# A change to a kernel

A Trainium2 kernel in raw Bass. Each change is traced through the code before it is run; then its result is given, and at the end why.

## The inputs

From the reference program:

~~~python
kernel_name = 'mk_cond_resid_d1_seqx_r8_9592f3'
_drawn_inputs = setup_inputs
def setup_inputs(seed: int=0):
    np.random.seed(seed)
    _w = jnp.asarray
    def _rec_inputs():
        import jax
        import jax.numpy as jnp
        _rk = jax.random.key(seed)
        x = -0.000125 + 0.9999 * jax.random.normal(jax.random.fold_in(_rk, 1), (64, 32, 512), jnp.float32)
        _lenS = 32 - jax.random.randint(jax.random.fold_in(_rk, 7), (64,), 0, max(1, 32 // 4) + 1, jnp.int32)
        _lenS2 = 32 - jax.random.randint(jax.random.fold_in(_rk, 8), (64,), 0, max(1, 32 // 4) + 1, jnp.int32)
        itok_B_0_7 = jax.random.randint(jax.random.fold_in(_rk, 11), (64,), 0, 8, jnp.int32)
        return (x, itok_B_0_7)
    x, itok_B_0_7 = _rec_inputs()
    def _L0_cond_setup():
        import jax, jax.numpy as jnp
        import numpy as np
        TOP_K = 2
        LANG_BIAS = 5.0
        SCALING = 32.0 / 16.0
        LANGUAGE_PAD_ID = -1
        key = jax.random.key(seed)
        ks = jax.random.split(key, 6)
        B, T, D, O, E, R = (4, 256, 512, 512, 8, 16)
        x = jax.random.normal(ks[0], (B, T, D), dtype=jnp.float32)
        language_ids = jax.random.randint(ks[1], (B,), 0, E).astype(jnp.int64)
        W = jax.random.normal(ks[2], (O, D), dtype=jnp.float32) * (1.0 / np.sqrt(D))
        Wr = jax.random.normal(ks[3], (E, D), dtype=jnp.float32) * (1.0 / np.sqrt(D))
        A = jax.random.normal(ks[4], (E, R, D), dtype=jnp.float32) * (1.0 / np.sqrt(D))
        Bm = jax.random.normal(ks[5], (O, R), dtype=jnp.float32) * 0.0
        Bm = jnp.broadcast_to(Bm, (E, O, R)) + jax.random.normal(ks[5], (E, O, R), dtype=jnp.float32) * 0.02
        return {'x': x, 'language_ids': language_ids, 'W': W, 'Wr': Wr, 'A': A, 'B': Bm}
    _L0_cond_all = _L0_cond_setup()
    _L0_cond_in = {k: v for k, v in _L0_cond_all.items() if k in ('W', 'Wr', 'A', 'B')}
    del _L0_cond_all
    return {'x': x, 'itok_B_0_7': itok_B_0_7, 'L0_cond_W': _L0_cond_in['W'], 'L0_cond_Wr': _L0_cond_in['Wr'], 'L0_cond_A': _L0_cond_in['A'], 'L0_cond_B': _L0_cond_in['B']}
def setup_inputs(seed=0):
    import zlib
    import numpy as np
    out = dict(_drawn_inputs(seed))
    spreads = {}
    factors = {'L0_cond_Wr': 5.002}
    for name, (base, spread) in spreads.items():
        noise = np.random.default_rng([zlib.crc32(name.encode()), seed]).standard_normal(out[name].shape)
        drawn = base * np.exp(spread * noise) if base else spread * noise
        out[name] = jnp.asarray(drawn.astype(out[name].dtype))
    for name, factor in factors.items():
        out[name] = (out[name] * factor).astype(out[name].dtype)
    return out
~~~

## The kernel

This version passes the check below.

~~~python
import concourse.bass as bass
from concourse import mybir
from contextlib import ExitStack
FP32 = mybir.dt.float32
FP32R = mybir.dt.float32r
BF16 = mybir.dt.bfloat16
I32 = mybir.dt.int32
U32 = mybir.dt.uint32
ALU = mybir.AluOpType
ACT = mybir.ActivationFunctionType
P = 128
SEQS, SEQ_LEN, D = 64, 32, 512
O = 512
E, R = 8, 16
TOKENS = SEQS * SEQ_LEN
TILES = TOKENS // P
KC = D // P
BANK = 512
ER = E * R
BASE = O // 2
REST = O - BASE
HEADS = REST + ER + E
SLOTS = 4
BATCH = 3
SQUARE = 32
PAIRS = 6
X_LOADS = {3: (6, 3), 5: (9, 3), 7: (12, 4)}
LANG_BIAS = 5.0
SCALING = 2.0
WARM_UP = 7
WIDTH = HEADS + BASE
FIRST = (0, 1)
FIRST_X = len(FIRST) * P
IDS = 4
MOVED = range(1, 14)
LAG = 3
def cond_resid_program(nc: bass.Bass, first: bass.AP, xT: bass.AP, x: bass.AP,
                       b: bass.AP, gh_blocks: bass.AP, out: bass.AP):
    ctx = ExitStack()
    with ctx:
        def sb(name, shape, dt=FP32):
            return ctx.enter_context(nc.sbuf_tensor(name, shape, dt))
        def ps(name):
            return ctx.enter_context(nc.psum_tensor(name, [P, BANK], FP32))
        def sem(name):
            return ctx.enter_context(nc.semaphore(name))
        first_sb = sb("first_sb", [P, KC, FIRST_X + IDS + WIDTH])
        xT_sb = sb("xT_sb", [P, TILES - len(FIRST), KC * P])
        x_sb = sb("x_sb", [P, TILES, D])
        out_sb = sb("out_sb", [P, TILES, O])
        w_hi = sb("w_hi", [P, KC, WIDTH], FP32R)
        w_lo = sb("w_lo", [P, KC, WIDTH], FP32R)
        b_sb = sb("b_sb", [ER, O])
        b_hi = sb("b_hi", [ER, O], FP32R)
        b_lo = sb("b_lo", [ER, O], FP32R)
        expert = sb("expert", [P, E], I32)
        bias = sb("bias", [P, E])
        ident = sb("ident", [P, P])
        x_hi = sb("x_hi", [P, SLOTS, KC * P], FP32R)
        x_lo = sb("x_lo", [P, SLOTS, KC * P], FP32R)
        gh = [sb(f"gh{s}", [P, ER]) for s in range(SLOTS)]
        blocks = [sb(f"blocks{s}", [P, ER]) for s in range(SLOTS)]
        ghT = [sb(f"ghT{s}", [ER, P]) for s in range(SLOTS)]
        ghT_hi = [sb(f"ghT_hi{s}", [ER, P], FP32R) for s in range(SLOTS)]
        ghT_lo = [sb(f"ghT_lo{s}", [ER, P], FP32R) for s in range(SLOTS)]
        logits = sb("logits", [P, E])
        top = sb("top", [P, E])
        top_at = sb("top_at", [P, E], U32)
        top_atf = sb("top_atf", [P, 2])
        e2 = sb("e2", [P, 1])
        den = sb("den", [P, 1])
        rden = sb("rden", [P, 1])
        second = sb("second", [P, E])
        gate = sb("gate", [P, E])
        base_ps = [ps(f"base_ps{s}") for s in range(SLOTS)]
        heads_ps = [ps(f"heads_ps{s}") for s in range(SLOTS)]
        ghT_ps = {0: base_ps[3][:, BASE:BASE + P]}
        for t in range(MOVED[-1] + 1, TILES):
            ghT_ps[t] = base_ps[(t + 1) % SLOTS][:, BASE:BASE + P]
        x_landed = sem("x_landed")
        xT_third = sem("xT_third")
        xT_group = sem("xT_group")
        x_first = [sem(f"x_first{i}") for i in range(2)]
        x_group = sem("x_group")
        wh_landed = sem("wh_landed")
        wb_landed = sem("wb_landed")
        wb1_landed = sem("wb1_landed")
        chunk_landed = [sem(f"chunk_landed{k}") for k in range(1, KC)]
        b_landed = sem("b_landed")
        out_stored = sem("out_stored")
        ident_zeroed = sem("ident_zeroed")
        ident_made = sem("ident_made")
        expert_made = sem("expert_made")
        bias_made = sem("bias_made")
        wh_hi_made = sem("wh_hi_made")
        w_hi_made = sem("w_hi_made")
        w_lo_made = sem("w_lo_made")
        b_hi_made = sem("b_hi_made")
        b_lo_made = sem("b_lo_made")
        chunk_hi_made = sem("chunk_hi_made")
        chunk_lo_made = sem("chunk_lo_made")
        x_hi_made = sem("x_hi_made")
        x_lo_made = sem("x_lo_made")
        heads_done = sem("heads_done")
        base_done = sem("base_done")
        logits_made = sem("logits_made")
        top_made = sem("top_made")
        top_at_made = sem("top_at_made")
        top_atf_made = sem("top_atf_made")
        e2_made = sem("e2_made")
        den_made = sem("den_made")
        rden_made = sem("rden_made")
        second_made = sem("second_made")
        gate_made = sem("gate_made")
        gh_made = sem("gh_made")
        transposed = sem("transposed")
        blocks_made = sem("blocks_made")
        blocks_stored = sem("blocks_stored")
        ghT_landed = [sem(f"ghT_landed{i}") for i in range(2)]
        tail_hi_made = sem("tail_hi_made")
        tail_lo_made = sem("tail_lo_made")
        ghT_hi_made = sem("ghT_hi_made")
        ghT_lo_made = sem("ghT_lo_made")
        lora_heads_done = sem("lora_heads_done")
        lora_base_done = sem("lora_base_done")
        heads_read = sem("heads_read")
        out_made = sem("out_made")
        heads_cols, base_cols, all_cols = slice(0, HEADS), slice(HEADS, WIDTH), slice(0, WIDTH)
        chunks = [slice(k * P, (k + 1) * P) for k in range(KC)]
        first_x = [first_sb[:, k, 0:FIRST_X].rearrange("p (t c) -> p t c", c=P) for k in range(KC)]
        ids_at = FIRST_X
        ids_sb = first_sb[:, 0, ids_at:ids_at + 1].bitcast(I32)
        w_sb = first_sb[:, :, FIRST_X + IDS:]
        w = first[:, :, FIRST_X + IDS:]
        block = ctx.enter_context(nc.Block())
        @block.sync
        def _(sp):
            def load(dst, src, t, n, landed):
                sp.dma_start(dst[:, bass.ds(t, n), :], src[:, bass.ds(t, n), :]).then_inc(landed, 16)
            def store(t, n):
                sp.dma_start(out[:, bass.ds(t, n), :], out_sb[:, bass.ds(t, n), :]).then_inc(out_stored, 16)
            def load_xT(t, n, landed):
                load(xT_sb, xT, t - len(FIRST), n, landed)
            def blocks_out(t):
                sp.wait_ge(blocks_made, t - MOVED[0] + 1)
                sp.dma_start(gh_blocks[t], blocks[t % SLOTS][:, :]).then_inc(blocks_stored, 16)
            def ghT_in(t):
                sp.wait_ge(blocks_stored, 16 * (t - MOVED[0] + 1))
                sp.dma_start(ghT[t % SLOTS][:, :].rearrange("p (i c) -> p i c", c=SQUARE),
                              gh_blocks[t].rearrange("(i r) (j c) -> (r j) i c", r=SQUARE,
                                                     c=SQUARE)).then_inc(ghT_landed[t % 2], 16)
            sp.dma_start(first_sb[:, 0, 0:FIRST_X + IDS], first[:, 0, 0:FIRST_X + IDS]).then_inc(x_landed, 16)
            sp.dma_start(w_sb[:, 0, base_cols], w[:, 0, base_cols]).then_inc(wb_landed, 16)
            sp.dma_start(w_sb[:, 1, base_cols], w[:, 1, base_cols]).then_inc(wb1_landed, 16)
            for k in range(2, KC):
                sp.dma_start(first_sb[:, k, :], first[:, k, :]).then_inc(chunk_landed[k - 1], 16)
            load_xT(2, 1, xT_third)
            sp.dma_start(b_sb[:, :], b).then_inc(b_landed, 16)
            load_xT(3, BATCH, xT_group)
            load(x_sb, x, 0, BATCH, x_first[0])
            load(x_sb, x, BATCH, BATCH, x_first[1])
            for t in MOVED:
                blocks_out(t)
                if t % 2 == 0 and PAIRS + t - 2 < TILES:
                    sp.wait_ge(xT_group, 16 * (t // 2))
                    load_xT(PAIRS + t - 2, 2, xT_group)
                elif t in X_LOADS:
                    at, n = X_LOADS[t]
                    if at > X_LOADS[LAG][0]:
                        sp.wait_ge(x_group, 16 * ((t - LAG) // 2))
                    load(x_sb, x, at, n, x_group)
                ghT_in(t)
                if t >= LAG:
                    sp.wait_ge(out_made, t - LAG + 1)
                    store(t - LAG, 1)
            for t in range(MOVED[-1] - LAG + 1, TILES - 2):
                sp.wait_ge(out_made, t + 1)
                store(t, 1)
            for t in range(TILES - 2, TILES):
                sp.wait_ge(heads_read, t + 1)
                sp.dma_start(out[:, t, BASE:O], out_sb[:, t, BASE:O]).then_inc(out_stored, 16)
                sp.wait_ge(out_made, t + 1)
                sp.dma_start(out[:, t, 0:BASE], out_sb[:, t, 0:BASE]).then_inc(out_stored, 16)
            sp.wait_ge(out_stored, 16 * (TILES - 2 + 4))
        @block.gpsimd
        def _(pool):
            nc.gpsimd.memset(ident[:, :], 0.0).then_inc(ident_zeroed, 1)
            nc.gpsimd.iota(expert[:, :], pattern=[[1, E]], base=0, channel_multiplier=0).then_inc(expert_made, 1)
            pool.wait_ge(ident_zeroed, 1)
            nc.gpsimd.affine_select(out=ident[:, :], in_=ident[:, :], compare_op=ALU.not_equal, fill=1.0, base=0,
                                    pattern=[[-1, P]], channel_multiplier=1).then_inc(ident_made, 1)
            def x_lower(t, s):
                pool.wait_ge(x_hi_made, t - 1)
                nc.gpsimd.tensor_tensor(x_lo[:, s, :], xT_sb[:, t - len(FIRST), :], x_hi[:, s, :].bitcast(FP32),
                                        ALU.subtract).then_inc(x_lo_made, 1)
            def chunk_lower(k, tiles):
                nc.gpsimd.tensor_tensor(x_lo[:, tiles, chunks[k]], first_x[k][:, tiles, :],
                                        x_hi[:, tiles, chunks[k]].bitcast(FP32), ALU.subtract).then_inc(chunk_lo_made, 1)
            for k in range(KC):
                pool.wait_ge(chunk_hi_made, k + 1)
                if k == 1:
                    chunk_lower(k, slice(0, 1))
                    chunk_lower(k, slice(1, 2))
                else:
                    chunk_lower(k, slice(0, 2))
            pool.wait_ge(b_lo_made, 1)
            x_lower(2, 2)
            x_lower(3, 3)
            with pool.Fori(0, TILES // SLOTS - 1) as g:
                for j in range(SLOTS, 2 * SLOTS):
                    x_lower(SLOTS * g + j, j % SLOTS)
        @block.scalar
        def _(act):
            def chunk_upper(k):
                nc.scalar.activation(x_hi[:, 0:2, chunks[k]], first_x[k], ACT.Copy).then_inc(chunk_hi_made, 1)
            def w_upper(k, cols):
                nc.scalar.activation(w_hi[:, k, cols], w_sb[:, k, cols], ACT.Copy).then_inc(w_hi_made, 1)
            def x_upper(t):
                s = t % SLOTS
                if t < 3:
                    act.wait_ge(xT_third, 16)
                elif t < PAIRS:
                    act.wait_ge(xT_group, 16)
                else:
                    act.wait_ge(xT_group, 16 * ((t - PAIRS) // 2 + 2))
                if t >= SLOTS:
                    act.wait_ge(base_done, t - SLOTS + 1)
                nc.scalar.activation(x_hi[:, s, :], xT_sb[:, t - len(FIRST), :], ACT.Copy).then_inc(x_hi_made, 1)
            def ghT_upper(t):
                s = t % SLOTS
                if t in MOVED:
                    act.wait_ge(ghT_landed[t % 2], 16 * ((t - MOVED[0]) // 2 + 1))
                    nc.scalar.activation(ghT_hi[s][:, :], ghT[s][:, :], ACT.Copy).then_inc(ghT_hi_made, 1)
                elif t < MOVED[0]:
                    act.wait_ge(transposed, t + 1)
                    nc.scalar.activation(ghT_hi[s][:, :], ghT_ps[t], ACT.Copy).then_inc(ghT_hi_made, 1)
                else:
                    act.wait_ge(transposed, t - len(MOVED) + 1)
                    nc.scalar.activation(ghT_hi[s][:, :], ghT_ps[t], ACT.Copy).then_inc(tail_hi_made, 1)
            def exponential(t):
                act.wait_ge(top_made, t + 1)
                nc.scalar.activation(e2[:, :], top[:, 0:1], ACT.Exp, scale=-1.0,
                                     bias=top[:, 1:2]).then_inc(e2_made, 1)
            act.dma_start(w_sb[:, 0, heads_cols], w[:, 0, heads_cols]).then_inc(wh_landed, 16)
            act.dma_start(first_sb[:, 1, 0:FIRST_X + IDS + HEADS],
                          first[:, 1, 0:FIRST_X + IDS + HEADS]).then_inc(chunk_landed[0], 16)
            act.wait_ge(x_landed, 16)
            chunk_upper(0)
            act.wait_ge(wb_landed, 16)
            w_upper(0, base_cols)
            for k in range(1, KC):
                act.wait_ge(chunk_landed[k - 1], 16)
                chunk_upper(k)
                if k == 1:
                    act.wait_ge(wb1_landed, 16)
                    w_upper(k, base_cols)
                else:
                    w_upper(k, all_cols)
            x_upper(2)
            act.wait_ge(b_landed, 16)
            nc.scalar.activation(b_hi[:, :], b_sb[:, :], ACT.Copy).then_inc(b_hi_made, 1)
            x_upper(3)
            exponential(0)
            exponential(1)
            ghT_upper(0)
            exponential(2)
            t0, t1, t2 = range(TILES - 3, TILES)
            for t in range(LAG, t0):
                if t > LAG:
                    ghT_upper(t - LAG)
                x_upper(t + 1)
                exponential(t)
            x_upper(t1)
            ghT_upper(t0 - 3)
            exponential(t0)
            ghT_upper(t0 - 2)
            x_upper(t2)
            ghT_upper(t0 - 1)
            exponential(t1)
            exponential(t2)
            ghT_upper(t0)
            ghT_upper(t1)
            ghT_upper(t2)
        @block.vector
        def _(dve):
            def ghT_lower(t):
                s = t % SLOTS
                if t in MOVED:
                    dve.wait_ge(ghT_hi_made, t + 1)
                    nc.vector.tensor_tensor(ghT_lo[s][:, :], ghT[s][:, :], ghT_hi[s][:, :].bitcast(FP32),
                                            ALU.subtract).then_inc(ghT_lo_made, 1)
                elif t < MOVED[0]:
                    dve.wait_ge(ghT_hi_made, t + 1)
                    nc.vector.tensor_tensor(ghT_lo[s][:, :], ghT_ps[t], ghT_hi[s][:, :].bitcast(FP32),
                                            ALU.subtract).then_inc(ghT_lo_made, 1)
                else:
                    dve.wait_ge(tail_hi_made, t - MOVED[-1])
                    nc.vector.tensor_tensor(ghT_lo[s][:, :], ghT_ps[t], ghT_hi[s][:, :].bitcast(FP32),
                                            ALU.subtract).then_inc(tail_lo_made, 1)
            def in_blocks(t, s):
                dve.wait_ge(gh_made, t + 1)
                nc.vector.transpose(blocks[s][:, :].rearrange("p (j c) -> p j c", c=SQUARE),
                                    gh[s][:, :].rearrange("p (r j) -> p j r", r=SQUARE)).then_inc(blocks_made, 1)
            def best_two(t):
                s = t % SLOTS
                dve.wait_ge(heads_done, t + 1)
                nc.vector.tensor_tensor(logits[:, :], heads_ps[s][:, HEADS - E:HEADS], bias[:, :],
                                        ALU.add).then_inc(logits_made, 1)
                dve.wait_ge(bias_made, 1)
                dve.wait_ge(logits_made, t + 1)
                nc.vector.max(top[:, :], logits[:, :]).then_inc(top_made, 1)
                dve.wait_ge(bias_made, 1)
                dve.wait_ge(top_made, t + 1)
                nc.vector.max_index(top_at[:, :], top[:, :], logits[:, :]).then_inc(top_at_made, 1)
                dve.wait_ge(top_at_made, t + 1)
                nc.vector.tensor_copy(top_atf[:, :], top_at[:, 0:2]).then_inc(top_atf_made, 1)
                dve.wait_ge(e2_made, t + 1)
                nc.vector.tensor_scalar(den[:, :], e2[:, :], 1.0, 1.0 / SCALING, ALU.add, ALU.mult).then_inc(den_made, 1)
            def gates(t):
                dve.wait_ge(top_atf_made, t + 1)
                nc.vector.tensor_scalar(second[:, :], expert[:, :], top_atf[:, 1:2], e2[:, :],
                                        ALU.is_equal, ALU.mult).then_inc(second_made, 1)
                dve.wait_ge(den_made, t + 1)
                nc.vector.reciprocal(rden[:, :], den[:, :]).then_inc(rden_made, 1)
                dve.wait_ge(second_made, t + 1)
                nc.vector.scalar_tensor_tensor(gate[:, :], expert[:, :], top_atf[:, 0:1], second[:, :],
                                               ALU.is_equal, ALU.add).then_inc(gate_made, 1)
            def gated(t):
                s = t % SLOTS
                dve.wait_ge(rden_made, t + 1)
                dve.wait_ge(gate_made, t + 1)
                nc.vector.scalar_tensor_tensor(
                    gh[s][:, :].rearrange("p (e r) -> p e r", r=R),
                    heads_ps[s][:, REST:REST + ER].rearrange("p (e r) -> p e r", r=R), rden[:, :],
                    gate[:, :].rearrange("p (e a) -> p e a", a=1).to_broadcast([P, E, R]),
                    ALU.mult, ALU.mult).then_inc(gh_made, 1)
            def out_rest(t):
                s = t % SLOTS
                dve.wait_ge(lora_heads_done, t + 1)
                if t < 2 * BATCH:
                    dve.wait_ge(x_first[t // BATCH], 16)
                else:
                    dve.wait_ge(x_group, 16 * min(t // BATCH - 1, len(X_LOADS)))
                nc.vector.tensor_tensor(out_sb[:, t, BASE:O], heads_ps[s][:, 0:REST], x_sb[:, t, BASE:O],
                                        ALU.add).then_inc(heads_read, 1)
            def out_base(t):
                s = t % SLOTS
                dve.wait_ge(lora_base_done, t + 1)
                nc.vector.tensor_tensor(out_sb[:, t, 0:BASE], base_ps[s][:, 0:BASE], x_sb[:, t, 0:BASE],
                                        ALU.add).then_inc(out_made, 1)
            def w_lower(k, cols):
                nc.vector.tensor_tensor(w_lo[:, k, cols], w_sb[:, k, cols], w_hi[:, k, cols].bitcast(FP32),
                                        ALU.subtract).then_inc(w_lo_made, 1)
            def heads_upper(k):
                nc.vector.tensor_copy(w_hi[:, k, heads_cols], w_sb[:, k, heads_cols]).then_inc(wh_hi_made, 1)
            dve.wait_ge(wh_landed, 16)
            heads_upper(0)
            dve.wait_ge(wh_hi_made, 1)
            w_lower(0, heads_cols)
            dve.wait_ge(w_hi_made, 1)
            w_lower(0, base_cols)
            dve.wait_ge(expert_made, 1)
            dve.wait_ge(x_landed, 16)
            nc.vector.tensor_scalar(bias[:, :], expert[:, :], ids_sb, LANG_BIAS, ALU.is_equal,
                                    ALU.mult).then_inc(bias_made, 1)
            dve.wait_ge(chunk_landed[0], 16)
            heads_upper(1)
            dve.wait_ge(wh_hi_made, 2)
            w_lower(1, heads_cols)
            dve.wait_ge(w_hi_made, 2)
            w_lower(1, base_cols)
            for k in range(2, KC):
                dve.wait_ge(w_hi_made, k + 1)
                w_lower(k, heads_cols)
                w_lower(k, base_cols)
            dve.wait_ge(b_hi_made, 1)
            nc.vector.tensor_tensor(b_lo[:, :], b_sb[:, :], b_hi[:, :].bitcast(FP32),
                                    ALU.subtract).then_inc(b_lo_made, 1)
            best_two(0)
            gates(0)
            gated(0)
            best_two(1)
            gates(1)
            gated(1)
            in_blocks(1, 1)
            ghT_lower(0)
            best_two(2)
            gates(2)
            gated(2)
            out_rest(0)
            in_blocks(2, 2)
            best_two(3)
            out_base(0)
            ghT_lower(1)
            gates(3)
            out_rest(1)
            gated(3)
            in_blocks(3, 3)
            best_two(4)
            out_base(1)
            ghT_lower(2)
            gates(4)
            gated(4)
            in_blocks(4, 0)
            t0, t1, t2 = range(TILES - 3, TILES)
            for t in range(LAG + 2, t0 - 1):
                if t > LAG + 2:
                    ghT_lower(t - LAG)
                out_rest(t - LAG)
                best_two(t)
                gates(t)
                gated(t)
                out_base(t - LAG)
                in_blocks(t, t % SLOTS)
            ghT_lower(t0 - 4)
            best_two(t0 - 1)
            out_rest(t0 - 4)
            gates(t0 - 1)
            gated(t0 - 1)
            in_blocks(t0 - 1, (t0 - 1) % SLOTS)
            out_base(t0 - 4)
            ghT_lower(t0 - 3)
            best_two(t0)
            ghT_lower(t0 - 2)
            out_rest(t0 - 3)
            gates(t0)
            gated(t0)
            in_blocks(t0, t0 % SLOTS)
            out_base(t0 - 3)
            out_rest(t0 - 2)
            out_base(t0 - 2)
            ghT_lower(t0 - 1)
            best_two(t1)
            gates(t1)
            gated(t1)
            out_rest(t0 - 1)
            out_base(t0 - 1)
            best_two(t2)
            ghT_lower(t0)
            ghT_lower(t1)
            gates(t2)
            gated(t2)
            out_rest(t0)
            out_base(t0)
            out_rest(t1)
            ghT_lower(t2)
            out_base(t1)
            out_rest(t2)
            out_base(t2)
        @block.tensor
        def _(pe):
            def product(dst, s, cols, k, n, last_n=2):
                xs = x_lo if n == 2 else x_hi
                ws = w_lo if n == 1 else w_hi
                return nc.tensor.matmul(dst, xs[:, s, chunks[k]], ws[:, k, cols],
                                        start=(k == 0 and n == 0), stop=(k == KC - 1 and n == last_n))
            def heads_product(s, k, n, last_n=2):
                return product(heads_ps[s][:, 0:HEADS], s, heads_cols, k, n, last_n)
            def base_product(s, k, n):
                return product(base_ps[s][:, 0:BASE], s, base_cols, k, n)
            def heads(s, ks):
                for k in ks:
                    for n in range(3):
                        last = heads_product(s, k, n)
                return last
            def base(s, ks):
                for k in ks:
                    for n in range(3):
                        last = base_product(s, k, n)
                return last
            def transpose(t):
                pe.wait_ge(gh_made, t + 1)
                nc.tensor.transpose(ghT_ps[t], gh[t % SLOTS][:, :], ident[:, :]).then_inc(transposed, 1)
            def lora(t, s, upper, lower, heads_done_only=False):
                halves = ((heads_ps[s][:, 0:REST], slice(BASE, O), lora_heads_done),
                          (base_ps[s][:, 0:BASE], slice(0, BASE), lora_base_done))
                pe.wait_ge(*upper)
                for bs in (b_hi, b_lo):
                    for dst, cols, _ in halves:
                        nc.tensor.matmul(dst, ghT_hi[s][:, :], bs[:, cols], start=False, stop=False,
                                         skip_group_check=True)
                pe.wait_ge(*lower)
                for dst, cols, done in halves:
                    last = nc.tensor.matmul(dst, ghT_lo[s][:, :], b_hi[:, cols], start=False, stop=True,
                                            skip_group_check=True)
                    if done is lora_heads_done or not heads_done_only:
                        last.then_inc(done, 1)
            def lora_of(t, s):
                lora(t, s, (ghT_hi_made, t + 1), (ghT_lo_made, t + 1))
            def lora_of_tail(t, heads_done_only=False):
                lora(t, t % SLOTS, (tail_hi_made, t - MOVED[-1]), (tail_lo_made, t - MOVED[-1]), heads_done_only)
            def heads_ready(t):
                pe.wait_ge(x_hi_made, t - 1)
                pe.wait_ge(x_lo_made, t - 1)
                if not (isinstance(t, int) and t < SLOTS):
                    pe.wait_ge(heads_read, t - SLOTS + 1)
            def base_ready(t):
                if not (isinstance(t, int) and t < SLOTS):
                    pe.wait_ge(out_made, t - SLOTS + 1)
            def step(t, j):
                s = j % SLOTS
                heads_ready(t)
                heads(s, range(KC)).then_inc(heads_done, 1)
                lora_of(t - LAG, (j - LAG) % SLOTS)
                base_ready(t)
                base(s, range(KC)).then_inc(base_done, 1)
            ones = nc.const_aps.tensor(1.0, [P, P], BF16)
            ones_moving = nc.const_aps.tensor(1.0, [P, BANK], BF16)
            def warm(times):
                for _ in range(times):
                    nc.tensor.matmul(base_ps[SLOTS - 1][:, :], ones, ones_moving, start=True, stop=True)
            warm(WARM_UP)
            pe.wait_ge(x_landed, 16)
            pe.wait_ge(wh_landed, 16)
            nc.tensor.matmul(heads_ps[0][:, 0:HEADS], first_x[0][:, 0, :], w_sb[:, 0, heads_cols],
                             start=True, stop=False)
            pe.wait_ge(chunk_hi_made, 1)
            pe.wait_ge(wh_hi_made, 1)
            heads_product(1, 0, 0)
            pe.wait_ge(w_hi_made, 1)
            for t in FIRST:
                base_product(t, 0, 0)
            pe.wait_ge(chunk_lo_made, 1)
            for t in FIRST:
                base_product(t, 0, 2)
            heads_product(1, 0, 2)
            pe.wait_ge(w_lo_made, 1)
            heads_product(1, 0, 1)
            pe.wait_ge(w_lo_made, 2)
            for t in FIRST:
                base_product(t, 0, 1)
            for k in range(1, KC):
                pe.wait_ge(chunk_hi_made, k + 1)
                if k == 1:
                    pe.wait_ge(wh_hi_made, 2)
                else:
                    pe.wait_ge(w_hi_made, k + 1)
                for t in FIRST:
                    heads_product(t, k, 0)
                if k == 1:
                    pe.wait_ge(w_hi_made, 2)
                for t in FIRST:
                    base_product(t, k, 0)
                if k == 1:
                    for t in FIRST:
                        pe.wait_ge(chunk_lo_made, t + 2)
                        heads_product(t, 1, 2)
                        base_product(t, 1, 2)
                else:
                    pe.wait_ge(chunk_lo_made, k + 2)
                    for t in FIRST:
                        heads_product(t, k, 2, last_n=1)
                    if k < KC - 1:
                        for t in FIRST:
                            base_product(t, k, 2)
                pe.wait_ge(w_lo_made, 2 * k + 1)
                for t in FIRST:
                    last = heads_product(t, k, 1, last_n=1)
                    if k == KC - 1:
                        last.then_inc(heads_done, 1)
                pe.wait_ge(w_lo_made, 2 * k + 2)
                for t in FIRST:
                    base_product(t, k, 1)
                    if k == KC - 1:
                        base_product(t, k, 2).then_inc(base_done, 1)
            pe.wait_ge(x_hi_made, 1)
            for k in range(KC):
                for n in range(2):
                    heads_product(2, k, n)
            pe.wait_ge(x_lo_made, 1)
            heads_product(2, 0, 2)
            for k in range(1, KC):
                last = heads_product(2, k, 2)
            last.then_inc(heads_done, 1)
            base(2, range(KC)).then_inc(base_done, 1)
            pe.wait_ge(ident_made, 1)
            transpose(0)
            pe.wait_ge(b_lo_made, 1)
            step(3, 3 + SLOTS)
            step(4, 4)
            with pe.Fori(0, 2) as g:
                for j in range(5, 5 + SLOTS):
                    step(SLOTS * g + j, j)
            t0, t1, t2 = range(TILES - 3, TILES)
            s0, s1, s2 = t0 % SLOTS, t1 % SLOTS, t2 % SLOTS
            step(t0, s0 + SLOTS)
            lora_of(t0 - 2, (t0 - 2) % SLOTS)
            heads_ready(t1)
            heads(s1, range(KC)).then_inc(heads_done, 1)
            lora_of(t0 - 1, (t0 - 1) % SLOTS)
            heads_ready(t2)
            heads(s2, range(KC)).then_inc(heads_done, 1)
            pe.wait_ge(out_made, t2 - SLOTS + 1)
            transpose(t1)
            base(s1, range(KC)).then_inc(base_done, 1)
            lora_of(t0, s0)
            pe.wait_ge(tail_lo_made, 1)
            base(s2, (0,))
            lora_of_tail(t1)
            pe.wait_ge(out_made, t2 - SLOTS + 2)
            transpose(t2)
            base(s2, (1, 2))
            lora_of_tail(t2, heads_done_only=True)
            base(s2, (3,)).then_inc(lora_base_done, 1)
def kernel(x, itok_B_0_7, L0_cond_W, L0_cond_Wr, L0_cond_A, L0_cond_B):
    import numpy as np
    import concourse.bacc as bacc
    from concourse.bass_utils import run_bass_kernel_spmd
    x, W, Wr, A, B = (np.asarray(a) for a in (x, L0_cond_W, L0_cond_Wr, L0_cond_A, L0_cond_B))
    tokens = x.reshape(P, TILES, KC, P)
    weights = np.concatenate([W[BASE:], A.reshape(ER, D), Wr, W[:BASE]]).reshape(WIDTH, KC, P).transpose(2, 1, 0)
    xT = tokens.transpose(3, 1, 2, 0)
    ahead = len(FIRST)
    first_x = xT[:, :ahead].transpose(0, 2, 1, 3).reshape(P, KC, FIRST_X)
    ids = np.asarray(itok_B_0_7).astype(np.int32).reshape(SEQS).repeat(P // SEQS).view(np.float32)
    ids = np.broadcast_to(ids.reshape(P, 1, 1), (P, KC, IDS))
    arrays = {
        "in_first": np.concatenate([first_x, ids, weights], axis=2),
        "in_xT": np.ascontiguousarray(xT[:, ahead:]).reshape(P, TILES - ahead, KC * P),
        "in_x": np.ascontiguousarray(tokens).reshape(P, TILES, D),
        "in_b": np.ascontiguousarray(B.transpose(0, 2, 1)).reshape(ER, O),
    }
    nc = bacc.Bacc("TRN2", target_bir_lowering=False, num_devices=1)
    args = [nc.dram_tensor(name, a.shape, mybir.dt.from_np(a.dtype), kind="ExternalInput").ap()
            for name, a in arrays.items()]
    args.append(nc.dram_tensor("gh_blocks", (TILES, P, ER), FP32, kind="Internal").ap())
    args.append(nc.dram_tensor("out", (P, TILES, O), FP32, kind="ExternalOutput").ap())
    cond_resid_program(nc, *args)
    r = run_bass_kernel_spmd(nc, [arrays], core_ids=[0])
    return r.results[0]["out"].reshape(SEQS, SEQ_LEN, O)
~~~

## The check

Each version is built for the chip and then run in the instruction-level simulator with its race detector on. The run must end, and the outputs must be finite and agree with the reference within bounds. A version can fail by a data race, a semaphore race, a deadlock, NaN or inf, wrong values, a read of memory that it has not written, or a refusal by the build. The simulator fills memory that was never written with NaN and refuses most reads of bytes that still belong to an earlier tile.

## Change 1, to the kernel above

~~~diff
--- before.py
+++ after.py
@@ -24,6 +24,7 @@
 BATCH = 3
 SQUARE = 32
 PAIRS = 6
+PLACED = range(4, 15)
 X_LOADS = {3: (6, 3), 5: (9, 3), 7: (12, 4)}
 LANG_BIAS = 5.0
 SCALING = 2.0
@@ -125,6 +126,8 @@
         lora_base_done = sem("lora_base_done")
         heads_read = sem("heads_read")
         out_made = sem("out_made")
+        x_placed = sem("x_placed")
+        out_copied = sem("out_copied")
         heads_cols, base_cols, all_cols = slice(0, HEADS), slice(HEADS, WIDTH), slice(0, WIDTH)
         chunks = [slice(k * P, (k + 1) * P) for k in range(KC)]
         first_x = [first_sb[:, k, 0:FIRST_X].rearrange("p (t c) -> p t c", c=P) for k in range(KC)]
@@ -139,6 +142,11 @@
                 sp.dma_start(dst[:, bass.ds(t, n), :], src[:, bass.ds(t, n), :]).then_inc(landed, 16)
             def store(t, n):
                 sp.dma_start(out[:, bass.ds(t, n), :], out_sb[:, bass.ds(t, n), :]).then_inc(out_stored, 16)
+            def base_out(t):
+                if t in PLACED:
+                    sp.wait_ge(out_copied, t - PLACED[0] + 1)
+                else:
+                    sp.wait_ge(out_made, t + 1 if t < PLACED[0] else t - len(PLACED) + 1)
             def load_xT(t, n, landed):
                 load(xT_sb, xT, t - len(FIRST), n, landed)
             def blocks_out(t):
@@ -171,15 +179,17 @@
                     load(x_sb, x, at, n, x_group)
                 ghT_in(t)
                 if t >= LAG:
-                    sp.wait_ge(out_made, t - LAG + 1)
+                    sp.wait_ge(heads_read, t - LAG + 1)
+                    base_out(t - LAG)
                     store(t - LAG, 1)
             for t in range(MOVED[-1] - LAG + 1, TILES - 2):
-                sp.wait_ge(out_made, t + 1)
+                sp.wait_ge(heads_read, t + 1)
+                base_out(t)
                 store(t, 1)
             for t in range(TILES - 2, TILES):
                 sp.wait_ge(heads_read, t + 1)
                 sp.dma_start(out[:, t, BASE:O], out_sb[:, t, BASE:O]).then_inc(out_stored, 16)
-                sp.wait_ge(out_made, t + 1)
+                base_out(t)
                 sp.dma_start(out[:, t, 0:BASE], out_sb[:, t, 0:BASE]).then_inc(out_stored, 16)
             sp.wait_ge(out_stored, 16 * (TILES - 2 + 4))
         @block.gpsimd
@@ -226,6 +236,21 @@
                 if t >= SLOTS:
                     act.wait_ge(base_done, t - SLOTS + 1)
                 nc.scalar.activation(x_hi[:, s, :], xT_sb[:, t - len(FIRST), :], ACT.Copy).then_inc(x_hi_made, 1)
+            def place_x(t):
+                s = t % SLOTS
+                if t < 2 * BATCH:
+                    act.wait_ge(x_first[t // BATCH], 16)
+                else:
+                    act.wait_ge(x_group, 16 * min(t // BATCH - 1, len(X_LOADS)))
+                if t - SLOTS < PLACED[0]:
+                    act.wait_ge(out_made, t - SLOTS + 1)
+                else:
+                    act.wait_ge(out_copied, t - SLOTS - PLACED[0] + 1)
+                nc.scalar.activation(base_ps[s][:, 0:BASE], x_sb[:, t, 0:BASE], ACT.Copy).then_inc(x_placed, 1)
+            def copy_base(t):
+                act.wait_ge(lora_base_done, t + 1)
+                nc.scalar.activation(out_sb[:, t, 0:BASE], base_ps[t % SLOTS][:, 0:BASE],
+                                     ACT.Copy).then_inc(out_copied, 1)
             def ghT_upper(t):
                 s = t % SLOTS
                 if t in MOVED:
@@ -264,23 +289,38 @@
             exponential(1)
             ghT_upper(0)
             exponential(2)
+            x_upper(4)
+            ghT_upper(1)
+            x_upper(5)
+            exponential(3)
+            place_x(4)
+            place_x(5)
+            ghT_upper(2)
+            exponential(4)
+            x_upper(6)
             t0, t1, t2 = range(TILES - 3, TILES)
-            for t in range(LAG, t0):
-                if t > LAG:
-                    ghT_upper(t - LAG)
-                x_upper(t + 1)
+            for t in range(5, t0):
+                if t - LAG in PLACED:
+                    copy_base(t - LAG)
+                place_x(t + 1)
                 exponential(t)
-            x_upper(t1)
-            ghT_upper(t0 - 3)
+                x_upper(t + 2)
+                ghT_upper(t - LAG + 1)
+            ghT_upper(t0 - 2)
+            copy_base(t0 - 3)
+            place_x(t1)
             exponential(t0)
-            ghT_upper(t0 - 2)
             x_upper(t2)
+            copy_base(t0 - 2)
             ghT_upper(t0 - 1)
             exponential(t1)
+            copy_base(t0 - 1)
             exponential(t2)
             ghT_upper(t0)
             ghT_upper(t1)
+            copy_base(t0)
             ghT_upper(t2)
+            copy_base(t1)
         @block.vector
         def _(dve):
             def ghT_lower(t):
@@ -395,9 +435,9 @@
             gates(3)
             out_rest(1)
             gated(3)
+            out_base(1)
             in_blocks(3, 3)
             best_two(4)
-            out_base(1)
             ghT_lower(2)
             gates(4)
             gated(4)
@@ -407,10 +447,11 @@
                 if t > LAG + 2:
                     ghT_lower(t - LAG)
                 out_rest(t - LAG)
+                if t - LAG not in PLACED:
+                    out_base(t - LAG)
                 best_two(t)
                 gates(t)
                 gated(t)
-                out_base(t - LAG)
                 in_blocks(t, t % SLOTS)
             ghT_lower(t0 - 4)
             best_two(t0 - 1)
@@ -418,7 +459,6 @@
             gates(t0 - 1)
             gated(t0 - 1)
             in_blocks(t0 - 1, (t0 - 1) % SLOTS)
-            out_base(t0 - 4)
             ghT_lower(t0 - 3)
             best_two(t0)
             ghT_lower(t0 - 2)
@@ -426,25 +466,20 @@
             gates(t0)
             gated(t0)
             in_blocks(t0, t0 % SLOTS)
-            out_base(t0 - 3)
             out_rest(t0 - 2)
-            out_base(t0 - 2)
             ghT_lower(t0 - 1)
             best_two(t1)
             gates(t1)
             gated(t1)
             out_rest(t0 - 1)
-            out_base(t0 - 1)
             best_two(t2)
             ghT_lower(t0)
             ghT_lower(t1)
             gates(t2)
             gated(t2)
             out_rest(t0)
-            out_base(t0)
             out_rest(t1)
             ghT_lower(t2)
-            out_base(t1)
             out_rest(t2)
             out_base(t2)
         @block.tensor
@@ -467,6 +502,13 @@
                 for k in ks:
                     for n in range(3):
                         last = base_product(s, k, n)
+                return last
+            def base_onto_x(s, ks):
+                for k in ks:
+                    for n in range(3):
+                        last = nc.tensor.matmul(base_ps[s][:, 0:BASE], (x_lo if n == 2 else x_hi)[:, s, chunks[k]],
+                                                (w_lo if n == 1 else w_hi)[:, k, base_cols], start=False,
+                                                stop=(k == KC - 1 and n == 2), skip_group_check=True)
                 return last
             def transpose(t):
                 pe.wait_ge(gh_made, t + 1)
@@ -494,16 +536,16 @@
                 pe.wait_ge(x_lo_made, t - 1)
                 if not (isinstance(t, int) and t < SLOTS):
                     pe.wait_ge(heads_read, t - SLOTS + 1)
-            def base_ready(t):
-                if not (isinstance(t, int) and t < SLOTS):
-                    pe.wait_ge(out_made, t - SLOTS + 1)
             def step(t, j):
                 s = j % SLOTS
                 heads_ready(t)
                 heads(s, range(KC)).then_inc(heads_done, 1)
                 lora_of(t - LAG, (j - LAG) % SLOTS)
-                base_ready(t)
-                base(s, range(KC)).then_inc(base_done, 1)
+                if isinstance(t, int) and t < PLACED[0]:
+                    base(s, range(KC)).then_inc(base_done, 1)
+                else:
+                    pe.wait_ge(x_placed, t - PLACED[0] + 1)
+                    base_onto_x(s, range(KC)).then_inc(base_done, 1)
             ones = nc.const_aps.tensor(1.0, [P, P], BF16)
             ones_moving = nc.const_aps.tensor(1.0, [P, BANK], BF16)
             def warm(times):
@@ -590,14 +632,15 @@
             lora_of(t0 - 1, (t0 - 1) % SLOTS)
             heads_ready(t2)
             heads(s2, range(KC)).then_inc(heads_done, 1)
-            pe.wait_ge(out_made, t2 - SLOTS + 1)
+            pe.wait_ge(out_copied, t2 - SLOTS - PLACED[0] + 1)
             transpose(t1)
-            base(s1, range(KC)).then_inc(base_done, 1)
+            pe.wait_ge(x_placed, t1 - PLACED[0] + 1)
+            base_onto_x(s1, range(KC)).then_inc(base_done, 1)
             lora_of(t0, s0)
             pe.wait_ge(tail_lo_made, 1)
             base(s2, (0,))
             lora_of_tail(t1)
-            pe.wait_ge(out_made, t2 - SLOTS + 2)
+            pe.wait_ge(out_copied, t2 - SLOTS + 1 - PLACED[0] + 1)
             transpose(t2)
             base(s2, (1, 2))
             lora_of_tail(t2, heads_done_only=True)
~~~

### Trace

1. Hunks in the diff's order.
- `PLACED = range(4, 15)`: tiles 4..14.
- Semaphores `x_placed`, `out_copied`.
- SP: `base_out`; stores now wait on `heads_read` plus `out_copied` or `out_made`.
- ACT: `place_x` writes `base_ps[s][:, 0:BASE]` from `x_sb`; `copy_base` moves that bank range to `out_sb`.
- ACT order: new prologue, loop `range(5, t0)`, new tail.
- DVE: `out_base(1)` moves ahead of `in_blocks(3, 3)`; `out_base` stays only for tiles 0..3 and 15.
- PE: `base_onto_x` (all `start=False`), `base_ready` removed, `step` waits on `x_placed`; the tail's two transposes wait on `out_copied`.

2. Operand legality. `place_x` is an fp32 ScalarE write to PSUM, `copy_base` an fp32 ScalarE read of PSUM into SBUF. The Trainium skill's PSUM page allows both, with 4-byte writes. No buffer is added.

3. Do the `start=False` matmuls add to x or overwrite it? The PSUM page says ScalarE writes neither set nor clear the written bits, and a matmul without `first_mm` adds where the bit is set. Bits per bank: tiles 0..3 each run `start=(k == 0 and n == 0)` over `base_ps[s][:, 0:BASE]`, setting the bits of columns 0..255 in banks 0..3. `transpose(0)` goes into bank 3, columns 256..383, and precedes `step(3, ...)`, whose base product then starts the bank afresh. No later start touches banks 0..2 before tile 14's products. In bank 3 the next is `transpose(t1)`, followed by `base(s2, (0,))` with its own start for tile 15. So for tiles 4..14 every bit is set, and x is added to.

4. Is x added exactly once? DVE's loop runs `out_base(t - LAG)` only when not in PLACED: t=5 gives 2, t=6 gives 3. Tiles 0 and 1 are explicit, and tile 15 ends with `out_base(t2)`. Copies: loop t=7..12 gives 4..9, the tail gives 10, 11, 12, 13, 14: eleven, matching `len(PLACED)`. Places: 4, 5, loop 6..13, then 14. `out_made` reaches 5, and `base_out(15)` waits 15-11+1 = 5. The counts agree.

5. Bank ownership. Can `place_x(t)` meet a PE or DVE access of the bank? `place_x(4)` waits `out_made` 1, after `out_base(0)`, which waited `lora_base_done` 1. `place_x(7)` waits 4. `place_x(8)` waits `out_copied` 8-4-4+1 = 1, the copy of tile 4, which waited `lora_base_done` 5. `place_x(14)` waits 7, the copy of 10. PE's next write waits `x_placed` t-3. Each bank passes by semaphore in both directions.

6. Tail banks. `transpose(t1)` writes bank 3 after `out_copied` 15-4-4+1 = 8, copies 4..11; tile 11 was bank 3's last. That also covers the start of tile 15's `base(s2, (0,))`, which additionally follows `tail_lo_made` 1. `transpose(t2)` writes bank 0 after 9, copies 4..12. `base_onto_x(s1, ...)` waits `x_placed` 11, the place of 14. Nothing overlaps.

7. Deadlock in the prologue. `x_upper(4)` needs `base_done` 1, given before step 3. `ghT_upper(1)` needs `in_blocks(1, 1)`, which DVE issues before `best_two(2)`. `exponential(3)` needs heads 3 only. `place_x(5)` needs `out_made` 2: DVE passes `best_two(3)` (exponential 3 already done), then `out_rest(1)` and `out_base(1)`, which need `lora_of(1)` in step 4; that lies before the `x_placed` wait and uses `ghT_lower(1)`. Had `out_base(1)` remained after `best_two(4)`, DVE would have waited on `exponential(4)`, queued behind `place_x(5)`; the moved line removes that cycle.

8. First and middle trips. ACT t=5: `place_x(6)` waits `out_made` 3; DVE runs `out_base(2)` before `best_two(5)`, so it does not depend on exponential 5. t=6 likewise gives 4. t=7: `copy_base(4)` needs step 7's `lora_of(4)`, which needs `ghT_lower(4)` at the head of DVE's trip 7, heads 7 (`x_upper(7)` in ACT trip 5, `heads_read` 4 from trip 6), and step 6's base, given by `place_x(6)`. `x_upper(9)` needs `base_done` 6, step 5. All producers are earlier.

9. SP against ACT. `ghT_upper(t-2)` in trip t needs `ghT_in(t-2)`, behind the store of tile t-6, which needs `copy_base(t-6)` from trip t-3. x loads: `place_x(9)` needs `x_group` 32, issued at SP t=5; `place_x(12)` needs 48, issued at SP t=7. `x_upper(14)` needs `xT_group` 96, issued at SP t=10. No cycle.

10. Tail deadlock. `copy_base(10)` needs step 13's lora: `heads_read` 10 comes from `out_rest(9)`, and `ghT_lower(10)` precedes `best_two(13)`. `place_x(14)` and `exponential(13)` follow. `copy_base(11)` needs step 13's base (`place_x(13)` in trip 12) and `ghT_lower(11)`. `copy_base(12)` needs `lora_of(12)`, after `ghT_lower(12)`, which precedes `best_two(14)`. `ghT_upper(14)` needs `transpose(t1)`, whose count 8 is reached. `copy_base(13)` follows `lora_of(13)`, and `copy_base(14)` follows `lora_of_tail(t1)`. The tail drains.

11. What did the removed `out_base` waits protect? `ghT_lo[s]` and `ghT_hi[s]` of tile t-4 are read by the base half of lora after `lora_heads_done`. Their rewrite by `ghT_upper(t)` and `ghT_lower(t)` follows `ghT_landed`, whose DMA SP issues after the store of t-4, which waited `out_copied`, hence `lora_base_done`. The ordering survives. The two parity semaphores keep their relation: the upper of t-3 or a later tile still precedes `exponential(t)`.

12. Stores: `out_sb[:, t, BASE:O]` was formerly covered by DVE order under `out_made`; the new `heads_read` wait covers it, and `base_out` covers columns 0..255. `x_group` increments stay ordered by SP's waits, so `place_x`'s thresholds are unambiguous.

13. Weighing: no fault survives. The riskiest access is the matmul accumulating onto ScalarE-written x, closed by the earlier `start` in each bank setting columns 0..255 and by `pe.wait_ge(x_placed, t - PLACED[0] + 1)`. The forecast is a pass; what remains is some risk in the dense ACT ordering.

Verdict before the run: it passes the check (chance of passing: 87 in 100).

### Result

The version passed the check. It also gave the right result on a Trainium2 chip.

## Why change 1 passed

A near version deadlocked:

~~~text
DeadlockException: Deadlock detected!
simulate(): machine quiescent with 49 timeline(s) still parked — deadlock:
  core 0 I-1118: parked on SemWait { wait: SyncWait { sync_type: semaphore, id: 146, ant_name: Some("ghT_hi_made"), wait_mode: sem_ge_reg, wait_value: None, wait_reg: Some("PE_tmp_1115") }, receive_overhead_ns: 29 }
  core 0 I-1137: pa
~~~

From that version to this one:

~~~diff
--- before.py
+++ after.py
@@ -436,7 +436,7 @@
             out_rest(1)
             gated(3)
+            out_base(1)
             in_blocks(3, 3)
             best_two(4)
-            out_base(1)
             ghT_lower(2)
             gates(4)
~~~

The tightest place is the ACT prologue: `exponential(3)`, `place_x(4)`, `place_x(5)`, `ghT_upper(2)`, `exponential(4)`. The call `place_x(5)` waits `out_made` 2, which only `out_base(1)` supplies. In this version DVE issues `out_base(1)` before `best_two(4)`. Its own need, `lora_of(1)`, runs in step 4 ahead of the `x_placed` wait, so the wait on ACT is met.

The near version has `out_base(1)` after `best_two(4)`. `best_two(4)` waits `e2_made` 5 from `exponential(4)`, which stands behind `place_x(5)` on ACT, which waits for `out_base(1)`. The message shows PE parked on `ghT_hi_made` with a register wait value. That is likely `lora_of(2)` in the first trip of the `Fori`, since `ghT_upper(2)` also stands behind `place_x(5)`. The deciding rule comes from the code: each engine meets its waits in program order, and these waits close a ring. In the kernel before the change ACT had no `place_x`, so the late `out_base(1)` was harmless.

The values hold because each bank's earlier `start` leaves the written bits of columns 0 to 255 set and, as the Trainium skill's PSUM page states, ScalarE writes change no bits and a matmul without `first_mm` adds where they are set. `x_placed` orders the write. The run on the chip agrees.

The trace in hindsight. The forecast was right, and step 7 decided it: it named the cycle that the near version then showed.

Step 7 is false in "`exponential(3)` needs heads 3 only": it waits `top_made` 4, and DVE reaches `best_two(3)` only after `out_rest(0)`, which needs `lora_of(0)`.

Step 11 is false in "follows `ghT_landed`" for tiles 14 and 15, which follow `transposed`, behind the `out_copied` waits of 8 and 9. Its "which waited `out_copied`" is false for tiles 4 to 7, where the store of t-4 waited `out_made`.

Step 11 is also false in naming `ghT_hi[s]`: after the matmul that raises `lora_heads_done`, the base half of `lora` still has to read only `ghT_lo[s]`.

Step 9 is false in "which needs `copy_base(t-6)` from trip t-3" for trips 5 to 9: in trips 6 to 9 the store of t-6 waits `out_made`, and in trip 5 no store precedes `ghT_in(3)`.

The orderings still hold. The result settles the doubt left in step 13 about ACT order; the chip's right result supports accumulating onto x in step 3.

To carry over. When work that waits on another engine's result is added to an in-order engine, check that the awaited instruction does not itself stand behind a wait on something queued later on the first engine. When matmuls accumulate onto ScalarE-written PSUM data, also check which earlier matmul left the written bits set in each bank.
